# A change to a kernel

A Trainium2 kernel in Tile for eight cores. Each change is traced through the code before it is run; then its result is given, and at the end why.

## The inputs

From the reference program:

~~~python
kernel_name = 'mk_recurrent_d2_jaxref_r8_f25901'
~~~

The reference program's inputs, by name, type and shape, before any split over the cores:

~~~text
L0_attn_hidden_states: bfloat16 [4, 1024, 128]
L0_attn_w_q: bfloat16 [1024, 128]
L0_attn_w_k: bfloat16 [256, 128]
L0_attn_w_v: bfloat16 [256, 128]
L0_attn_w_o: bfloat16 [128, 1024]
L0_attn_w_kgen: bfloat16 [3, 128]
L0_attn_b_kgen: bfloat16 [3]
L0_attn_w_conv: bfloat16 [128, 1, 3]
L0_attn_b_conv: bfloat16 [128]
L0_ffn_Wr: bfloat16 [128, 8]
L0_ffn_br: bfloat16 [8]
L0_ffn_W1: bfloat16 [8, 128, 512]
L0_ffn_b1: bfloat16 [8, 512]
L0_ffn_W2: bfloat16 [8, 512, 128]
L0_ffn_b2: bfloat16 [8, 128]
L1_attn_Wqkv: bfloat16 [1536, 128]
L1_attn_Wo: bfloat16 [128, 512]
L1_ffn_router_w: bfloat16 [128, 16]
L1_ffn_router_b: bfloat16 [16]
L1_ffn_w1: bfloat16 [16, 128, 256]
L1_ffn_b1: bfloat16 [16, 256]
L1_ffn_w2: bfloat16 [16, 256, 128]
L1_ffn_b2: bfloat16 [16, 128]
~~~

## The kernel

This version passes the check below. Parts that the changes do not touch are left out, as marked.

~~~python
import numpy as np
import ml_dtypes
import concourse.bass as bass
import concourse.tile as tile
from concourse import mybir
F32 = mybir.dt.float32
BF = mybir.dt.bfloat16
F16 = mybir.dt.float16
U32 = mybir.dt.uint32
AF = mybir.ActivationFunctionType
ALU = mybir.AluOpType
AX = mybir.AxisListType
ET = mybir.EngineType
# ... lines 14 to 17 left out
def _tables():
    eye = np.eye(128, dtype=np.float32)
    ind = (np.arange(128)[:, None] // 8 == np.arange(16)[None, :]).astype(np.float32)
    pos = np.arange(1024, dtype=np.float32)[:, None]
    div = np.exp(np.arange(0, 64, 2, dtype=np.float32) * np.float32(-np.log(10000.0) / 64))
    ang = pos * div
    pe = np.stack([np.sin(ang), np.cos(ang)], -1).reshape(1024, 64).astype(np.float32)
    peT = pe.reshape(4, 128, 2, 64).transpose(3, 0, 2, 1).reshape(64, 1024)
    pek = np.concatenate([peT, peT], 0)
    peq = np.stack([pek.reshape(128, 4, 2, 128)[:, :, hb].reshape(128, 512) / 8 for hb in range(2)])
    q = np.arange(128)
    masks = []
    for hb in range(2):
        tk = (2 * q[None, :] + np.arange(2)[:, None]).reshape(256)
        m = np.where(tk[None, :] <= 2 * q[:, None] + hb, 0.0, NEG).astype(np.float32)
        wide = np.concatenate([np.zeros((128, 768), np.float32), m], 1)
        mT = m.reshape(128, 2, 128).transpose(2, 1, 0).reshape(128, 256)
        masks.append(np.concatenate([wide, mT], 1))
    return dict(
        bfc=np.concatenate([eye, ind], 1).astype(ml_dtypes.bfloat16),
        idh=eye.astype(np.float16),
        c64=np.full((1, 8192), 64.0, np.float16),
        pek=pek.astype(np.float16),
        peq=peq.astype(np.float16),
        msk=np.stack(masks).astype(ml_dtypes.bfloat16),
    )
def kernel(tc, ins, outs):
    nc = tc.nc
    T = {k: nc.inline_tensor(v, name="tab_" + k) for k, v in _tables().items()}
    pid = nc.partition_id()
    hb = pid % 2
    r0 = (pid // 2) * 2
    with tc.sbuf_pool(name="sb", bufs=1) as sb, tc.sbuf_pool(name="wk", bufs=2) as wk, \
            tc.psum_pool(name="psS", bufs=2) as psS, tc.psum_pool(name="ps1", bufs=1) as ps1, \
            tc.tile_pool(name="dram", bufs=1, space=bass.MemoryType.DRAM) as dr:
        with nc.allow_low_precision(reason="16-bit operands for matmul"):
            _body(tc, nc, ins, outs[0], T, hb, r0, sb, wk, psS, ps1, dr)
def _body(tc, nc, ins, out, T, hb, r0, sb, wk, psS, ps1, dr):
    V, A, G, P, SP = nc.vector, nc.scalar, nc.gpsimd, nc.tensor, nc.sync
    A.preload_act_table_set("natural_log_exp_and_others")
    def S_tile(name="S", shape=(128, 1024), dt=F32):
        return psS.tile(list(shape), dt, name=name, tag="S")
    def mm(shape, dt=F32, name="mm"):
        return ps1.tile(shape, dt, name=name, tag="mm", bufs=2)
    def load(name, shape, src, eng=SP, dt=BF):
        t = sb.tile(shape, dt, name=name)
        eng.dma_start(out=t[:], in_=src)
        return t
    xs = sb.tile([128, 4, 2, 128], BF, name="xs")
    xv = ins["L0_attn_hidden_states"][0].rearrange("(Q p a) e -> p Q a e", Q=4, a=2)
    SP.dma_start(out=xs[:, 0:2], in_=xv[:, 0:2])
    A.dma_start(out=xs[:, 2:4], in_=xv[:, 2:4])
    idh = load("idh", [128, 128], T["idh"][:, :], A, F16)
    bfc = load("bfc", [128, 144], T["bfc"][:, :])
    idb = bfc[:, 0:128]
    ind = bfc[:, 128:144]
    stg = wk.tile([128, 4096], BF, name="stg", tag="E", bufs=4)
    wq_n = stg[:, 0:1024].rearrange("p (c e) -> p c e", c=8)
    A.dma_start(out=wq_n, in_=ins["L0_attn_w_q"][:, :].rearrange("(p c) e -> p c e", c=8))
    wkv_n = stg[:, 1024:1536].rearrange("p (s c e) -> p s c e", s=2, c=2)
    SP.dma_start(out=wkv_n[:, 0], in_=ins["L0_attn_w_k"][:, :].rearrange("(p c) e -> p c e", c=2))
    SP.dma_start(out=wkv_n[:, 1], in_=ins["L0_attn_w_v"][:, :].rearrange("(p c) e -> p c e", c=2))
    wconv = load("wconv", [128, 3], ins["L0_attn_w_conv"][:, :, :].rearrange("e o k -> e (o k)"), A)
    bconv = load("bconv", [128, 1], ins["L0_attn_b_conv"][:].rearrange("(e o) -> e o", o=1), A)
    wkgen = load("wkgen", [128, 3], ins["L0_attn_w_kgen"][:, :].rearrange("k e -> e k"))
    bkgen = load("bkgen", [128, 3], ins["L0_attn_b_kgen"][:].partition_broadcast(128))
    Wr = load("Wr", [128, 8], ins["L0_ffn_Wr"][:, :])
    br = load("br", [128, 8], ins["L0_ffn_br"][:].partition_broadcast(128))
    ones = sb.tile([128, 512], F16, name="ones")
    V.memset(ones[:], 1.0)
    epsb = sb.tile([128, 1], F32, name="epsb")
# ... lines 89 to 96 stand in the diff
    G.memset(xnT[:, 0:1], 0.0)
    G.memset(xnT[:, 1025:1026], 0.0)
    for i in range(6):
        wu = S_tile("wu", [128, 512])
        P.matmul(wu[:], lhsT=ones[:, 0:128], rhs=ones[:], start=True, stop=True)
    def rstd_of(var, n, name):
        t = wk.tile([128, n], F32, name=name + "_l")
        A.activation(t[:], var, AF.Ln, bias=epsb[:])
        r = wk.tile([128, n], F32, name=name + "_r")
        A.activation(r[:], t[:], AF.Exp, scale=-0.5)
        return r
    xn = stg[:, 2048:3072].bitcast(F16).rearrange("p (i e) -> p i e", i=8)
    mv = wk.tile([128, 8, 2], F32, name="mv")
    rss = []
    for h in range(2):
        for i in range(4 * h, 4 * h + 4):
            st = wk.tile([128, 6], F32, name="st", bufs=4)
            V.bn_stats(out=st[:], in_=xs[:, i // 2, i % 2])
            V.bn_aggr(out=mv[:, i], in_=st[:])
        rss.append(rstd_of(mv[:, 4 * h:4 * h + 4, 1], 4, "ln0"))
    wqT = sb.tile([128, 1024], BF, name="wqT")
    wkD = sb.tile([128, 4, 2, 64], BF, name="wkD")
    wvT = sb.tile([128, 256], BF, name="wvT")
    tk = mm([128, 4, 128], BF, name="tk")
    for s in range(2):
        for c in range(2):
            P.transpose(tk[:, 2 * s + c], wkv_n[:, s, c], idb)
    for u in range(2):
        A.copy(out=wkD[:, :, u, :].rearrange("e g (m c) -> e c g m", c=2),
               in_=tk[:, 0:2].rearrange("e c (g m) -> e c g m", g=4))
    for h in range(2):
        for i in range(4 * h, 4 * h + 4):
            V.tensor_scalar(out=xn[:, i], in0=xs[:, i // 2, i % 2], scalar1=mv[:, i, 0:1],
                            scalar2=rss[h][:, i - 4 * h:i - 4 * h + 1], op0=ALU.subtract, op1=ALU.mult)
        tp = S_tile("tpx", [128, 4, 128], F16)
        for a in range(4):
            P.transpose(tp[:, a], xn[:, 4 * h + a], idh[:])
        (V.tensor_copy if h else A.copy)(
            out=xnT[:, 1 + 512 * h:513 + 512 * h].rearrange("e (Q p a) -> e Q a p", Q=2, a=2),
            in_=tp[:].rearrange("e (Q a) p -> e Q a p", Q=2))
    for c0 in range(0, 8, 4):
        tq = mm([128, 4, 128], BF, name="tq")
        for c in range(4):
            P.transpose(tq[:, c], wq_n[:, c0 + c], idb)
        A.copy(out=wqT[:].rearrange("e (p c) -> e c p", c=8)[:, c0:c0 + 4], in_=tq[:])
    A.copy(out=wvT[:].rearrange("e (p c) -> e c p", c=2), in_=tk[:, 2:4])
    wcf = sb.tile([128, 4], F32, name="wcf")
    G.tensor_copy(out=wcf[:, 0:3], in_=wconv[:])
    G.tensor_copy(out=wcf[:, 3:4], in_=bconv[:])
    dg = sb.tile([128, 3, 128], BF, name="dg")
    for j in range(3):
        G.tensor_scalar(out=dg[:, j], in0=idb, scalar1=wcf[:, j:j + 1], scalar2=None, op0=ALU.mult)
    wkr = sb.tile([128, 11], F32, name="wkr")
    G.tensor_copy(out=wkr[:, 0:3], in_=wkgen[:])
    G.tensor_copy(out=wkr[:, 3:11], in_=Wr[:])
    xown = xnT[:, 1:1025].rearrange("e (n b) -> e b n", b=2)[:, bass.ds(hb, 1), :]
    hT = sb.tile([128, 1024], F16, name="hT")
    for h in range(2):
        cp = S_tile("cp", [128, 512])
        for j in range(3):
            P.matmul(cp[:], lhsT=dg[:, j], rhs=xnT[:, 512 * h + j:512 * h + j + 512], start=(j == 0), stop=(j == 2))
        if h == 0:
            A.activation(hT[:, 0:512], cp[:], AF.Identity, bias=wcf[:, 3:4])
        else:
            V.tensor_scalar(out=hT[:, 512:1024], in0=cp[:], scalar1=wcf[:, 3:4], scalar2=None, op0=ALU.add)
    hown = hT[:].rearrange("e (n b) -> e b n", b=2)[:, bass.ds(hb, 1), :]
    cps = mm([128, 1])
    for i in range(8):
        P.matmul(cps[:], lhsT=xn[:, i], rhs=ones[:, 0:1], start=(i == 0), stop=(i == 7))
    ctxb = sb.tile([128, 128], F32, name="ctxb")
    V.tensor_scalar(out=ctxb[:], in0=cps[:].to_broadcast([128, 128]), scalar1=1.0 / 1024, scalar2=None, op0=ALU.mult)
    gps = mm([128, 11])
    P.matmul(gps[:], lhsT=ctxb[:], rhs=wkr[:], start=True, stop=True)
    dyn = sb.tile([128, 3], F32, name="dyn")
    V.tensor_tensor(out=dyn[:], in0=gps[:, 0:3], in1=bkgen[:], op=ALU.add)
    sc = sb.tile([128, 8], F32, name="sc")
    V.tensor_tensor(out=sc[:], in0=gps[:, 3:11], in1=br[:], op=ALU.add)
    A.activation(dyn[:], dyn[:], AF.Exp, scale=-1.0)
    V.tensor_scalar(out=dyn[:], in0=dyn[:], scalar1=1.0, scalar2=None, op0=ALU.add)
    V.reciprocal(out=dyn[:], in_=dyn[:])
    gt = sb.tile([128, 1], F32, name="gt")
    V.tensor_reduce(out=gt[:], in_=dyn[:], axis=AX.X, op=ALU.add)
    gsq = sb.tile([128, 1], F32, name="gsq")
    V.tensor_scalar(out=gsq[:], in0=gt[:], scalar1=gt[:], scalar2=1.0 / 72, op0=ALU.mult, op1=ALU.mult)
    gv = sb.tile([128, 1], F32, name="gv")
    V.tensor_scalar(out=gv[:], in0=gt[:], scalar1=1.0 / (3 * (16.0 + 1e-9)), scalar2=None, op0=ALU.mult)
# ... lines 183 to 208 stand in the diff
    V.max_index(out=i8[:], in_max=m8[:], in_values=sc[:])
    ex = SP.value_load(i8[0:1, 0:1], min_val=0, max_val=7)
    W1s = load("W1s", [128, 512], ins["L0_ffn_W1"][bass.ds(ex, 1)].rearrange("o h f -> (o h) f"))
    W2s = load("W2s", [128, 4, 128], ins["L0_ffn_W2"][bass.ds(ex, 1)].rearrange("o (p c) h -> (o p) c h", c=4))
    b1r = load("b1r", [1, 512], ins["L0_ffn_b1"][bass.ds(ex, 1)])
    b2r = load("b2r", [1, 128], ins["L0_ffn_b2"][bass.ds(ex, 1)])
    stg2 = wk.tile([128, 4096], BF, name="stg2", tag="E", bufs=4)
    wo_n = stg2[:, 0:1024]
    SP.dma_start(out=wo_n, in_=ins["L0_attn_w_o"][:, :])
    wo1_n = stg2[:, 1024:1536]
    SP.dma_start(out=wo1_n, in_=ins["L1_attn_Wo"][:, :])
    wl1 = stg2[:, 1536:3072].rearrange("p (c e) -> p c e", c=12)
    for hh in range(2):
        for q in range(3):
            SP.dma_start(
                out=wl1[64 * hh:64 * hh + 64, 4 * q:4 * q + 4],
                in_=ins["L1_attn_Wqkv"][:, :].rearrange("(x h s d) e -> h s d x e", h=2, s=3, d=64)[hh, q])
    pek = load("pek", [128, 1024], T["pek"][:, :], dt=F16)
    peq = load("peq", [128, 512], T["peq"][bass.ds(hb, 1)].rearrange("o d n -> (o d) n"), dt=F16)
    msk = load("msk", [128, 1280], T["msk"][bass.ds(hb, 1)].rearrange("o d n -> (o d) n"))
    rw = load("rw", [128, 16], ins["L1_ffn_router_w"][:, :])
    rb = load("rb", [1, 16], ins["L1_ffn_router_b"][:].rearrange("(o e) -> o e", o=1))
    b1n = load("b1n", [16, 256], ins["L1_ffn_b1"][:, :])
    b2n = load("b2n", [16, 128], ins["L1_ffn_b2"][:, :])
    w1 = load("w1", [128, 16, 256], ins["L1_ffn_w1"][:, :, :].rearrange("g h i -> h g i"))
    w2 = load("w2", [128, 16, 2, 128], ins["L1_ffn_w2"][:, :, :].rearrange("g (p c) h -> p g c h", c=2))
    sg = sb.tile([128, 512], F32, name="sg")
    g0s = sb.tile([128, 512], F32, name="g0s")
    hm0 = sb.tile([128, 4, 512], F16, name="hm0")
    b1s = sb.tile([128, 4], F32, name="b1s")
    xo = sb.tile([128, 4, 128], BF, name="xo")
    def silu_steps(g, s):
        def a():
            A.activation(s, g, AF.Exp, scale=-1.0)
            V.tensor_scalar(out=s, in0=s, scalar1=1e18, scalar2=None, op0=ALU.min)
        def b():
            A.activation(s, s, AF.Ln, bias=1.0)
        def c():
# ... lines 247 to 295 stand in the diff
    kP = sb.tile([128, 4, 1024], F16, name="kP")
    ka = sb.tile([65, 8, 1024], F16, name="ka")
    SP.dma_start(out=ka[64:65].rearrange("p h n -> p (h n)"), in_=T["c64"][:, :])
    qP = sb.tile([128, 4, 4, 128], F16, name="qP")
    qa = sb.tile([65, 4, 8, 128], F16, name="qa")
# ... lines 301 to 306 stand in the diff
        with tc.collective(replica_groups=RG, shared_outs=[dst], sems=1) as cc:
            (recv,) = cc.sems
# ... lines 309 to 326 stand in the diff
                for i in range(8):
                    P.matmul(dn[:, 2 * hh + u], lhsT=E[:, hh, i, 128 * u:128 * u + 128], rhs=ind, start=(i == 0), stop=(i == 7))
        rr = wk.tile([128, 64], BF, name="rr")
# ... lines 330 to 335 stand in the diff
        W = E[:].bitcast(F16)
# ... lines 337 to 354 stand in the diff
        t = wk.tile([128, 128], F32, name="t0")
        V.tensor_tensor(out=t[:], in0=s0[:], in1=sg[:, 128 * Q:128 * Q + 128], op=ALU.mult)
        V.tensor_tensor(out=x1[:, Q], in0=t[:], in1=xo[:, Q], op=ALU.add)
        st = wk.tile([128, 6], F32, name="st", bufs=4)
        V.bn_stats(out=st[:], in_=x1[:, Q])
        mv2 = wk.tile([128, 2], F32, name="mv2")
        V.bn_aggr(out=mv2[:], in_=st[:])
        ve = wk.tile([128, 1], F32, name="ve")
        G.tensor_scalar(out=ve[:], in0=mv2[:, 1:2], scalar1=1e-5, scalar2=None, op0=ALU.add)
        rs2 = wk.tile([128, 1], F32, name="rs2")
# ... lines 365 to 430 stand in the diff
                for y in range(hs):
                    h = ha + y
                    for kb in range(nb):
                        dg_ = kb >= 2 * Q
                        P.matmul(Sv[:, y * nb + kb], lhsT=ka[:, h, 128 * kb:128 * kb + 128], rhs=qa[:, Q, h],
                                 start=True, stop=not dg_)
                        if dg_:
                            P.matmul(Sv[:, y * nb + kb], lhsT=idb,
                                     rhs=msk[:, 1024 + 128 * (kb - 2 * Q):1152 + 128 * (kb - 2 * Q)], start=False, stop=True)
                E1 = wk.tile([128, 8, 128], F16, name="E1", bufs=3)
                A.activation(E1[:, 0:hs * nb], Sv[:, 0:hs * nb], AF.Exp)
                if hooks:
                    hooks.pop(0)()
                for y in range(hs):
                    h = ha + y
                    for kb in range(nb):
                        P.matmul(av[:, h - h0], lhsT=E1[:, y * nb + kb], rhs=v1[:, kb, h], start=(kb == 0), stop=(kb == nb - 1))
            rc = wk.tile([128, 4], F32, name="rc")
            V.reciprocal(out=rc[:], in_=av[:, :, 64])
            V.tensor_tensor(out=o1[:, h0:h0 + 4], in0=av[:, :, 0:64], in1=rc[:, :, None].to_broadcast([128, 4, 64]), op=ALU.mult)
        t = mm([128, 4, 128], F16, name="ot")
        for x in range(4):
            P.transpose(t[:, x], o1[:, 2 * x:2 * x + 2].rearrange("p h d -> p (h d)"), idh[:])
        oT1 = wk.tile([128, 4, 128], F16, name="oT1")
        V.tensor_copy(out=oT1[:], in_=t[:])
        s1 = sb.tile([128, 128], F32, name="s1_%d" % Q)
        sp = mm([128, 128])
        for x in range(4):
            P.matmul(sp[:], lhsT=oT1[:, x], rhs=wo1T[:, x], start=(x == 0), stop=(x == 3))
        V.tensor_copy(out=s1[:], in_=sp[:])
        return s1
    def l1_router(Q0, n):
        lg = mm([128, n, 16], name="lg")
        for j in range(n):
            P.matmul(lg[:, j], lhsT=xnj[:, Q0 + j], rhs=rw[:], start=True, stop=False)
            P.matmul(lg[:, j], lhsT=ones[0:1, 0:128], rhs=rb[:], start=False, stop=True)
        lgs = wk.tile([128, n, 16], F32, name="lgs%d" % n)
        V.tensor_copy(out=lgs[:], in_=lg[:])
        t8 = wk.tile([128, n, 8], F32, name="t8%d" % n)
        for j in range(n):
# ... lines 471 to 477 stand in the diff
        V.tensor_reduce(out=sm[:], in_=ce[:], axis=AX.X, op=ALU.add)
        V.reciprocal(out=sm[:], in_=sm[:])
        V.tensor_tensor(out=ceh[:, Q0:Q0 + n], in0=ce[:], in1=sm[:, :, None].to_broadcast([128, n, 16]), op=ALU.mult)
# ... lines 481 to 528 stand in the diff
            t = wk.tile([128, 128], F32, name="t0")
            V.tensor_tensor(out=t[:], in0=s1s[j][:], in1=sl[:, 128 * (Q0 + j):128 * (Q0 + j) + 128], op=ALU.mult)
            V.tensor_tensor(out=x2[:, j], in0=t[:], in1=x1[:, Q0 + j], op=ALU.add)
        aot = wk.tile([128, 4096], BF, name="ao%d" % n, tag="E", bufs=4)
        ao = aot[:, 0:1024 * n].rearrange("p (r j e) -> p r j e", r=8, j=n)
        exchange(x2[:].rearrange("p j e -> p (j e)"), aot[:, 0:1024 * n].rearrange("p (r f) -> p r f", r=8))
        k = 0
        for b in range(4):
            for j in range(n):
                (SP if k % 2 == 0 or n > 1 else A).dma_start(
                    out=out[b, 256 * (Q0 + j):256 * (Q0 + j) + 256].rearrange("(p a) e -> p a e", a=2),
# ... lines 540 to 579 stand in the diff
~~~

## The check

Each version is built for the chip and then run in the instruction-level simulator with its race detector on. The run must end, and the outputs must be finite and agree with the reference within bounds. A version can fail by a data race, a semaphore race, a deadlock, NaN or inf, wrong values, a read of memory that it has not written, or a refusal by the build. The simulator fills memory that was never written with NaN and refuses most reads of bytes that still belong to an earlier tile. Tile gives a tile its slot at its first write; tiles of one tag take their slots in the order in which the code first writes them, while other ready work may be reordered; a deadlock over slots is found when the kernel is built.

## Change 1, to the kernel above

~~~diff
--- before.py
+++ after.py
@@ -89,8 +89,6 @@
     V.memset(epsb[:], 1e-5)
     mhalf = sb.tile([128, 1], F32, name="mhalf")
     V.memset(mhalf[:], -0.5)
-    ebase = sb.tile([128, 48], F32, name="ebase")
-    G.memset(ebase[:], float(np.e))
     zer = sb.tile([1, 512], F16, name="zer")
     G.memset(zer[:], 0.0)
     xnT = sb.tile([128, 1026], F16, name="xnT")
@@ -183,26 +181,30 @@
     qT = sb.tile([128, 8, 512], F16, name="qT")
     kT = sb.tile([128, 4, 1024], F16, name="kT")
     va = sb.tile([128, 8, 256], F16, name="va")
-    def qk_proj(g):
-        kp = S_tile("kp") if g == 0 else None
+    def qk_first():
+        kp = S_tile("kp")
         for h in range(2):
-            d = kp[:, 512 * h:512 * h + 512] if g == 0 else mm([128, 512], name="kq")[:]
-            P.matmul(d, lhsT=wkD[:, g].rearrange("e u d -> e (u d)"),
+            P.matmul(kp[:, 512 * h:512 * h + 512], lhsT=wkD[:, 0].rearrange("e u d -> e (u d)"),
                      rhs=hT[:, 512 * h:512 * h + 512], start=True, stop=True)
-            if g:
-                (A.copy if g == 1 else V.tensor_copy)(out=kT[:, g, 512 * h:512 * h + 512], in_=d)
-        if g == 0:
-            A.copy(out=kT[:, g], in_=kp[:])
+        A.copy(out=kT[:, 0], in_=kp[:])
+        qp = S_tile("qp")
         for u in range(2):
-            qp = mm([128, 512], name="kq")
-            P.matmul(qp[:], lhsT=wqT[:, 256 * g + 128 * u:256 * g + 128 * u + 128], rhs=hown, start=True, stop=True)
-            V.tensor_scalar(out=qT[:, 2 * g + u], in0=qp[:], scalar1=gsq[:], scalar2=None, op0=ALU.mult)
-    def v_proj():
-        for g in range(4):
-            vp = mm([128, 2, 256])
-            for u in range(2):
-                P.matmul(vp[:, u], lhsT=hT[:, 2 * g + u::8], rhs=wvT[:], start=True, stop=True)
-            V.tensor_scalar(out=va[:, 2 * g:2 * g + 2], in0=vp[:], scalar1=gv[:], scalar2=None, op0=ALU.mult)
+            P.matmul(qp[:, 512 * u:512 * u + 512], lhsT=wqT[:, 128 * u:128 * u + 128], rhs=hown, start=True, stop=True)
+        V.tensor_scalar(out=qT[:, 0:2], in0=qp[:].rearrange("p (u n) -> p u n", u=2), scalar1=gsq[:], scalar2=None, op0=ALU.mult)
+    def k_piece(g, h):
+        kp = mm([128, 512], name="kq")
+        P.matmul(kp[:], lhsT=wkD[:, g].rearrange("e u d -> e (u d)"),
+                 rhs=hT[:, 512 * h:512 * h + 512], start=True, stop=True)
+        (A.copy if g == 1 else V.tensor_copy)(out=kT[:, g, 512 * h:512 * h + 512], in_=kp[:])
+    def q_piece(g, u):
+        qp = mm([128, 512], name="kq")
+        P.matmul(qp[:], lhsT=wqT[:, 256 * g + 128 * u:256 * g + 128 * u + 128], rhs=hown, start=True, stop=True)
+        V.tensor_scalar(out=qT[:, 2 * g + u], in0=qp[:], scalar1=gsq[:], scalar2=None, op0=ALU.mult)
+    def v_piece(g):
+        vp = mm([128, 2, 256])
+        for u in range(2):
+            P.matmul(vp[:, u], lhsT=hT[:, 2 * g + u::8], rhs=wvT[:], start=True, stop=True)
+        V.tensor_scalar(out=va[:, 2 * g:2 * g + 2], in0=vp[:], scalar1=gv[:], scalar2=None, op0=ALU.mult)
     m8 = sb.tile([128, 8], F32, name="m8")
     V.max(out=m8[:], in_=sc[:])
     i8 = sb.tile([128, 8], U32, name="i8")
@@ -247,49 +249,57 @@
             A.activation(s, s, AF.Exp, scale=-1.0)
             V.tensor_tensor(out=s, in0=g, in1=s, op=ALU.mult)
         return a, b, c
-    def ffn0():
-        b1p = mm([128, 4])
-        for c in range(4):
-            P.matmul(b1p[:, c:c + 1], lhsT=b1r[:, c::4], rhs=ones[0:1, 0:1], start=True, stop=True)
-        V.tensor_copy(out=b1s[:], in_=b1p[:])
-        for c in range(4):
+    def ffn0_pieces():
+        st = {}
+        def bias():
+            b1p = mm([128, 4])
+            for c in range(4):
+                P.matmul(b1p[:, c:c + 1], lhsT=b1r[:, c::4], rhs=ones[0:1, 0:1], start=True, stop=True)
+            V.tensor_copy(out=b1s[:], in_=b1p[:])
+        def up(c):
             fp = mm([128, 512])
             P.matmul(fp[:], lhsT=W1s[:, c::4], rhs=xown, start=True, stop=True)
             V.tensor_scalar(out=hm0[:, c], in0=fp[:], scalar1=b1s[:, c:c + 1], scalar2=0.0, op0=ALU.add, op1=ALU.max)
-        g0 = mm([128, 512])
-        for Q in range(4):
-            gq = g0[:, 128 * Q:128 * Q + 128]
+        def down(Q):
+            if Q % 2 == 0:
+                st["g"] = mm([128, 2, 128])
+            gq = st["g"][:, Q % 2]
             for c in range(4):
                 P.matmul(gq, lhsT=hm0[:, c, 128 * Q:128 * Q + 128], rhs=W2s[:, c], start=(c == 0), stop=False)
             P.matmul(gq, lhsT=ones[0:1, 0:128], rhs=b2r[:], start=False, stop=True)
-        V.tensor_copy(out=g0s[:], in_=g0[:])
-        G.tensor_copy(out=xo[:], in_=xs[:].rearrange("p Q a e -> p Q (a e)").rearrange("p Q (a e) -> p a Q e", a=2)[:, bass.ds(hb, 1)].rearrange("p o Q e -> p (o Q) e"))
+            if Q % 2 == 1:
+                V.tensor_copy(out=g0s[:, 128 * (Q - 1):128 * (Q + 1)], in_=st["g"][:].rearrange("p j e -> p (j e)"))
+        return [bias] + [lambda c=c: up(c) for c in range(4)] + [lambda Q=Q: down(Q) for Q in range(4)]
+    G.tensor_copy(out=xo[:], in_=xs[:].rearrange("p Q a e -> p a Q e")[:, bass.ds(hb, 1)].rearrange("p o Q e -> p (o Q) e"))
     woT = sb.tile([128, 8, 128], BF, name="woT")
     wl1T = sb.tile([128, 3, 4, 128], BF, name="wl1T")
     wo1T = sb.tile([128, 4, 128], BF, name="wo1T")
     b1T = sb.tile([128, 2, 16], F32, name="b1T")
-    def late_weights():
-        for c0 in range(0, 8, 4):
+    def late_pieces():
+        def wo(c0):
             t = mm([128, 4, 128], BF, name="tw")
             for c in range(4):
                 P.transpose(t[:, c], wo_n[:, 128 * (c0 + c):128 * (c0 + c) + 128], idb)
             V.tensor_copy(out=woT[:, c0:c0 + 4], in_=t[:])
-        for s in range(3):
+        def wl(q):
             t = mm([128, 4, 128], BF, name="tw")
             for c in range(4):
-                P.transpose(t[:, c], wl1[:, 4 * s + c], idb)
-            if s == 0:
-                V.tensor_scalar(out=wl1T[:, s], in0=t[:], scalar1=0.125, scalar2=None, op0=ALU.mult)
+                P.transpose(t[:, c], wl1[:, 4 * q + c], idb)
+            if q == 0:
+                V.tensor_scalar(out=wl1T[:, q], in0=t[:], scalar1=0.125, scalar2=None, op0=ALU.mult)
             else:
-                V.tensor_copy(out=wl1T[:, s], in_=t[:])
-        t = mm([128, 4, 128], BF, name="tw")
-        for c in range(4):
-            P.transpose(t[:, c], wo1_n[:, 128 * c:128 * c + 128], idb)
-        V.tensor_copy(out=wo1T[:], in_=t[:])
-        t = mm([128, 2, 16], BF, name="tb")
-        for c in range(2):
-            P.transpose(t[:, c], b1n[:, c::2], idb[0:16, 0:16])
-        V.tensor_copy(out=b1T[:], in_=t[:])
+                V.tensor_copy(out=wl1T[:, q], in_=t[:])
+        def w1o():
+            t = mm([128, 4, 128], BF, name="tw")
+            for c in range(4):
+                P.transpose(t[:, c], wo1_n[:, 128 * c:128 * c + 128], idb)
+            V.tensor_copy(out=wo1T[:], in_=t[:])
+        def b1():
+            t = mm([128, 2, 16], BF, name="tb")
+            for c in range(2):
+                P.transpose(t[:, c], b1n[:, c::2], idb[0:16, 0:16])
+            V.tensor_copy(out=b1T[:], in_=t[:])
+        return [lambda: wo(0), lambda: wo(4), lambda: wl(0), lambda: wl(1), lambda: wl(2), w1o, b1]
     x1 = sb.tile([128, 4, 128], F32, name="x1")
     xnj = sb.tile([128, 4, 128], F16, name="xnj")
     xp = sb.tile([128, 4, 2, 128], F16, name="xp")
@@ -301,6 +311,7 @@
     v1 = sb.tile([128, 8, 8, 65], F16, name="v1")
     G.memset(v1[:, :, :, 64:65], 1.0)
     ceh = sb.tile([128, 4, 16], F16, name="ceh")
+    ceT = sb.tile([16, 4, 128], F16, name="ceT")
     g1 = sb.tile([128, 512], F32, name="g1")
     sl = sb.tile([128, 512], F32, name="sl")
     def exchange(src, dst):
@@ -309,18 +320,21 @@
             inc = cc.remote_dma_broadcast_einops(dst, src, remote_sem=recv, repeat="R p f -> S p R f")
             cc.wait_inc(recv, inc, acquire=[dst])
     oTs = {}
-    def l0_scores(Q, g):
-        E = wk.tile([128, 2, 8, 256], BF, name="E", tag="E", bufs=4)
-        for ip in range(4):
-            S = S_tile()
-            Sv = S[:].rearrange("p (h i q) -> p h i q", h=2, i=2)
-            for i in range(2):
-                for hh in range(2):
-                    P.matmul(Sv[:, hh, i], lhsT=kT[64 * hh:64 * hh + 64, g, 2 * ip + i::8],
-                             rhs=qT[64 * hh:64 * hh + 64, 2 * g:2 * g + 2, 128 * Q:128 * Q + 128], start=True, stop=True)
-            A.activation(E[:, :, 2 * ip:2 * ip + 2, :], Sv, AF.Exp)
-        return E
-    def l0_norm(E):
+    Es, Ws, avs, rbcs, mvs = {}, {}, {}, {}, {}
+    def l0_score(n, ip):
+        Q, g = n // 4, n % 4
+        if ip == 0:
+            Es[n] = wk.tile([128, 2, 8, 256], BF, name="E", tag="E", bufs=4)
+        E = Es[n]
+        S = S_tile()
+        Sv = S[:].rearrange("p (h i q) -> p h i q", h=2, i=2)
+        for i in range(2):
+            for hh in range(2):
+                P.matmul(Sv[:, hh, i], lhsT=kT[64 * hh:64 * hh + 64, g, 2 * ip + i::8],
+                         rhs=qT[64 * hh:64 * hh + 64, 2 * g:2 * g + 2, 128 * Q:128 * Q + 128], start=True, stop=True)
+        A.activation(E[:, :, 2 * ip:2 * ip + 2, :], Sv, AF.Exp)
+    def l0_den(n):
+        E = Es[n]
         dn = ps1.tile([128, 4, 16], F32, name="dn", tag="dt")
         for hh in range(2):
             for u in range(2):
@@ -330,6 +344,10 @@
         V.reciprocal(out=rr[:], in_=dn[:].rearrange("p a c -> p (a c)"))
         rbc = wk.tile([128, 4, 128], BF, name="rbc")
         G.tensor_copy(out=rbc[:].rearrange("p a (c k) -> p (a c) k", k=8), in_=rr[:, :, None].to_broadcast([128, 64, 8]))
+        rbcs[n] = rbc
+    def l0_weight(n):
+        E = Es.pop(n)
+        rbc = rbcs.pop(n)
         rt = ps1.tile([128, 4, 128], BF, name="rt", tag="dt")
         for a in range(4):
             P.transpose(rt[:, a], rbc[:, a], idb)
@@ -337,18 +355,23 @@
         rv = rt[:].rearrange("p (h a) q -> p h (a q)", h=2)[:, :, None, :].to_broadcast([128, 2, 4, 256])
         for k in range(2):
             V.tensor_tensor(out=W[:, :, 4 * k:4 * k + 4], in0=E[:, :, 4 * k:4 * k + 4], in1=rv, op=ALU.mult)
-        return W
-    def l0_av(Q, g, W):
+        Ws[n] = W
+    def l0_av(n, half):
+        Q, g = n // 4, n % 4
         if Q not in oTs:
             oTs[Q] = wk.tile([128, 8, 128], F16, name="oT")
-        av = ps1.tile([128, 256], F32, name="av", tag="av")
-        P.matmul(av[:], lhsT=ones[:, 0:128], rhs=ones[:, 0:256], start=True, stop=True)
-        for i in range(8):
+        W = Ws[n]
+        if half == 0:
+            avs[n] = ps1.tile([128, 256], F32, name="av", tag="av")
+        av = avs[n]
+        for i in range(4 * half, 4 * half + 4):
             for hh in range(2):
                 P.matmul(av[64 * hh:64 * hh + 64, :], lhsT=va[:, i, 64 * g:64 * g + 64], rhs=W[:, hh, i], start=(i == 0), stop=(i == 7))
-        V.tensor_copy(out=oTs[Q][:, 2 * g:2 * g + 2].rearrange("p u q -> p (u q)"), in_=av[:])
+        if half == 1:
+            V.tensor_copy(out=oTs[Q][:, 2 * g:2 * g + 2].rearrange("p u q -> p (u q)"), in_=av[:])
+            Ws.pop(n), avs.pop(n)
     def l0_tail(Q):
-        oT = oTs[Q]
+        oT = oTs.pop(Q)
         s0 = ps1.tile([128, 128], F32, name="s0", tag="av")
         for pr in range(8):
             P.matmul(s0[:], lhsT=oT[:, pr], rhs=woT[:, pr], start=(pr == 0), stop=(pr == 7))
@@ -365,66 +388,74 @@
         G.tensor_tensor(out=rs2[:], in0=ve[:], in1=mhalf[:], op=ALU.pow)
         xn2 = wk.tile([128, 128], F16, name="xn2")
         V.tensor_scalar(out=xn2[:], in0=x1[:, Q], scalar1=mv2[:, 0:1], scalar2=rs2[:], op0=ALU.subtract, op1=ALU.mult)
+        mvs[Q] = xn2
+    def l0_send(Q):
+        xn2 = mvs.pop(Q)
         t = ps1.tile([128, 128], F16, name="tx2", tag="av")
         P.transpose(t[:], xn2[:], idh[:])
         V.tensor_copy(out=xnj[:, Q], in_=t[:])
         allx = wk.tile([128, 8, 128], F16, name="allx")
         exchange(xnj[:, Q], allx[:])
         G.tensor_copy(out=xp[:, Q], in_=allx[:, bass.ds(r0, 2), :])
-    def l1_qkv(Q):
-        pair = xp[:, Q].rearrange("e b k -> e (b k)")
+    def qkv_pieces(Q):
         cols = slice(256 * Q, 256 * Q + 256)
-        for x in range(2):
+        def k(x):
             t = mm([128, 2, 256])
             for y in range(2):
-                P.matmul(t[:, y], lhsT=wl1T[:, 1, 2 * x + y], rhs=pair, start=True, stop=True)
+                P.matmul(t[:, y], lhsT=wl1T[:, 1, 2 * x + y], rhs=xp[:, Q].rearrange("e b k -> e (b k)"), start=True, stop=True)
             V.tensor_tensor(out=kP[:, 2 * x:2 * x + 2, cols], in0=t[:],
                             in1=pek[:, cols][:, None, :].to_broadcast([128, 2, 256]), op=ALU.add)
-        t = mm([128, 4, 128])
-        for y in range(4):
-            P.matmul(t[:, y], lhsT=wl1T[:, 0, y], rhs=xnj[:, Q], start=True, stop=True)
-        V.tensor_tensor(out=qP[:, Q], in0=t[:],
-                        in1=peq[:, 128 * Q:128 * Q + 128][:, None, :].to_broadcast([128, 4, 128]), op=ALU.add)
-        for hh in range(2):
-            SP.dma_start(out=ka[0:64, hh::2, cols], in_=kP[64 * hh:64 * hh + 64, :, cols])
-            SP.dma_start(out=qa[0:64, Q, hh::2], in_=qP[64 * hh:64 * hh + 64, Q])
-        for b in range(2):
+            if x == 1:
+                for hh in range(2):
+                    SP.dma_start(out=ka[0:64, hh::2, cols], in_=kP[64 * hh:64 * hh + 64, :, cols])
+        def q():
+            t = mm([128, 4, 128])
+            for y in range(4):
+                P.matmul(t[:, y], lhsT=wl1T[:, 0, y], rhs=xnj[:, Q], start=True, stop=True)
+            V.tensor_tensor(out=qP[:, Q], in0=t[:],
+                            in1=peq[:, 128 * Q:128 * Q + 128][:, None, :].to_broadcast([128, 4, 128]), op=ALU.add)
+            for hh in range(2):
+                SP.dma_start(out=qa[0:64, Q, hh::2], in_=qP[64 * hh:64 * hh + 64, Q])
+        def v(b):
             t = mm([128, 8, 64])
             P.matmul(t[:], lhsT=xp[:, Q, b], rhs=wl1T[:, 2].rearrange("e x f -> e (x f)"), start=True, stop=True)
             V.tensor_copy(out=v1[:, 2 * Q + b, :, 0:64], in_=t[:])
-    def l1_max(Q):
-        mx = wk.tile([128, 8], F32, name="mx")
+        return [q, lambda: k(0), lambda: k(1), lambda: v(0), lambda: v(1)]
+    def max_pieces(Q):
+        mx = sb.tile([128, 8], F32, name="mx%d" % Q)
         nk = 256 * (Q + 1)
-        for h2 in range(4):
-            for c0 in range(0, nk, 512):
-                n = min(512, nk - c0)
-                last = c0 + n == nk
-                for hh in range(2):
-                    h = 2 * h2 + hh
-                    s = mm([128, 512], name="s1")
-                    P.matmul(s[:, 0:n], lhsT=qP[64 * hh:64 * hh + 64, Q, h2], rhs=kP[64 * hh:64 * hh + 64, h2, c0:c0 + n],
-                             start=True, stop=True)
-                    if last:
-                        jk = wk.tile([128, 512], BF, name="jk")
-                        V.tensor_tensor_reduce(out=jk[:, 0:n], in0=s[:, 0:n], in1=msk[:, 1024 - n:1024], scale=1.0,
-                                               scalar=(mx[:, h:h + 1] if c0 else -3e38), op0=ALU.add, op1=ALU.max,
-                                               accum_out=mx[:, h:h + 1])
-                    else:
-                        V.tensor_reduce(out=mx[:, h:h + 1], in_=s[:, 0:n], axis=AX.X, op=ALU.max)
-        mh = wk.tile([128, 8], F16, name="mh")
-        V.tensor_scalar(out=mh[:], in0=mx[:], scalar1=-1.0 / 64, scalar2=None, op0=ALU.mult)
-        t = mm([8, 128], F16, name="mt")
-        P.transpose(t[:], mh[:], idh[:])
-        mr = wk.tile([8, 128], F16, name="mr")
-        V.tensor_copy(out=mr[:], in_=t[:])
-        SP.dma_start(out=qa[64:65, Q], in_=mr[:])
+        def piece(h2, c0):
+            n = min(512, nk - c0)
+            ss = [mm([128, 512], name="s1") for hh in range(2)]
+            for hh in range(2):
+                P.matmul(ss[hh][:, 0:n], lhsT=qP[64 * hh:64 * hh + 64, Q, h2], rhs=kP[64 * hh:64 * hh + 64, h2, c0:c0 + n],
+                         start=True, stop=True)
+            for hh in range(2):
+                h = 2 * h2 + hh
+                s = ss[hh]
+                if c0 + n == nk:
+                    jk = wk.tile([128, 512], BF, name="jk")
+                    V.tensor_tensor_reduce(out=jk[:, 0:n], in0=s[:, 0:n], in1=msk[:, 1024 - n:1024], scale=1.0,
+                                           scalar=(mx[:, h:h + 1] if c0 else -3e38), op0=ALU.add, op1=ALU.max,
+                                           accum_out=mx[:, h:h + 1])
+                else:
+                    V.tensor_reduce(out=mx[:, h:h + 1], in_=s[:, 0:n], axis=AX.X, op=ALU.max)
+        def rows():
+            mh = wk.tile([128, 8], F16, name="mh")
+            V.tensor_scalar(out=mh[:], in0=mx[:], scalar1=-1.0 / 64, scalar2=None, op0=ALU.mult)
+            t = mm([8, 128], F16, name="mt")
+            P.transpose(t[:], mh[:], idh[:])
+            mr = wk.tile([8, 128], F16, name="mr")
+            V.tensor_copy(out=mr[:], in_=t[:])
+            SP.dma_start(out=qa[64:65, Q], in_=mr[:])
+        return [lambda h2=h2, c0=c0: piece(h2, c0) for h2 in range(4) for c0 in range(0, nk, 512)] + [rows]
     def l1_attn(Q, hooks=()):
         hooks = list(hooks)
         nb = 2 * Q + 2
         hs = max(1, 8 // nb)
         o1 = wk.tile([128, 8, 64], F16, name="o1")
         for h0 in range(0, 8, 4):
-            av = ps1.tile([128, 4, 65], F32, name="av1", tag="av")
+            av = ps1.tile([128, 4, 65], F32, name="av1", tag="mm" if h0 else "av", bufs=2 if h0 else 1)
             for ha in range(h0, h0 + 4, hs):
                 S = S_tile()
                 Sv = S[:].rearrange("p (x q) -> p x q", q=128)
@@ -471,7 +502,7 @@
             V.max(out=t8[:, j], in_=lgs[:, j])
         ce = wk.tile([128, n, 16], F32, name="ce%d" % n)
         V.tensor_tensor(out=ce[:], in0=lgs[:], in1=t8[:, :, 0:1].to_broadcast([128, n, 16]), op=ALU.subtract)
-        G.tensor_tensor(out=ce[:], in0=ebase[:, 0:16 * n].rearrange("p (j x) -> p j x", j=n), in1=ce[:], op=ALU.pow)
+        A.activation(ce[:], ce[:], AF.Exp)
         for j in range(n):
             V.scalar_tensor_tensor(out=ce[:, j], in0=lgs[:, j], scalar=t8[:, j, 3:4], in1=ce[:, j], op0=ALU.is_ge, op1=ALU.mult)
         sm = wk.tile([128, n], F32, name="sm%d" % n)
@@ -481,48 +512,50 @@
         t = mm([16, n, 128], F16, name="ct")
         for j in range(n):
             P.transpose(t[:, j], ceh[:, Q0 + j], idh[:])
-        ceT = wk.tile([16, n, 128], F16, name="ceT%d" % n)
-        V.tensor_copy(out=ceT[:], in_=t[:])
-        cd = dr.tile([16, n * 128], F16, name="cd%d" % n)
-        SP.dma_start(out=cd[:, :], in_=ceT[:].rearrange("e j q -> e (j q)"))
-        cbs = []
-        per = 4096 // (128 * n)
-        for e0 in range(0, 16, per):
-            ne = min(per, 16 - e0)
-            cb = wk.tile([128, 4096], F16, name="cb", tag="E", bufs=4)
-            (SP if len(cbs) % 2 == 0 else G).dma_start(
-                out=cb[:, 0:ne * n * 128],
-                in_=cd[e0:e0 + ne, :].rearrange("e q -> (e q)").partition_broadcast(128))
-            cbs.append(cb)
-        return ceT, cbs, per
-    def l1_ffn(Q0, n, rt):
-        ceT, cbs, per = rt
-        N = 128 * n
-        fa = ps1.tile([128, n, 128], F32, name="fa", tag="dt" if n > 1 else "av")
-        P.matmul(fa[:].rearrange("p j e -> p (j e)"), lhsT=zer[0:1, 0:128], rhs=zer[0:1, 0:N], start=True, stop=False)
-        for j in range(n):
+        V.tensor_copy(out=ceT[:, Q0:Q0 + n], in_=t[:])
+        if n > 1:
+            cd = dr.tile([16, n * 128], F16, name="cd")
+            SP.dma_start(out=cd[:, :], in_=ceT[:, Q0:Q0 + n].rearrange("e j q -> e (j q)"))
+            cbs = []
+            for e0 in range(0, 16, 8):
+                cb = wk.tile([128, 4096], F16, name="cb", tag="E", bufs=4)
+                (SP if e0 == 0 else G).dma_start(out=cb[:, 0:8 * n * 128],
+                                                 in_=cd[e0:e0 + 8, :].rearrange("e q -> (e q)").partition_broadcast(128))
+                cbs.append(cb[:, 0:8 * n * 128].rearrange("p (e q) -> p e q", e=8))
+            return cbs
+        cb = sb.tile([128, 16, 128], F16, name="cb3")
+        for e0 in range(0, 16, 4):
+            t = mm([128, 4, 128], F16, name="cbp")
+            for e in range(4):
+                P.transpose(t[:, e], ceh[:, Q0, e0 + e:e0 + e + 1].to_broadcast([128, 128]), idh[:])
+            V.tensor_copy(out=cb[:, e0:e0 + 4], in_=t[:])
+        return cb
+    def l1_ffn(cbA, cbB):
+        fa = ps1.tile([128, 4, 128], F32, name="fa", tag="dt")
+        P.matmul(fa[:].rearrange("p j e -> p (j e)"), lhsT=zer[0:1, 0:128], rhs=zer[0:1, 0:512], start=True, stop=False)
+        for j in range(4):
             P.matmul(fa[:, j], lhsT=ceT[:, j], rhs=b2n[:], start=False, stop=False)
-        xm = xnj[:, Q0:Q0 + n].rearrange("e j p -> e (j p)")
-        for e0 in range(0, 16, 4 // min(n, 4) if n == 1 else 1):
-            ne = 4 if n == 1 else 1
+        xm = xnj[:].rearrange("e j p -> e (j p)")
+        hgs = []
+        for e in range(16):
+            if e % 4 == 0 and e < 8:
+                hgs.append(wk.tile([128, 4, 2, 512], F16, name="hg", tag="E", bufs=4))
             hp = S_tile("hp")
-            hv = hp[:].rearrange("p (x q) -> p x q", q=128 if n == 1 else 512)
-            hg = wk.tile([128, 2 * ne, N], F16, name="hg%d" % n, tag="hg", bufs=3)
-            for ei in range(ne):
-                for c in range(2):
-                    P.matmul(hv[:, 2 * ei + c, 0:N], lhsT=w1[:, e0 + ei, c::2], rhs=xm, start=True, stop=True)
-            for ei in range(ne):
-                for c in range(2):
-                    A.activation(hg[:, 2 * ei + c], hv[:, 2 * ei + c, 0:N], AF.Gelu, bias=b1T[:, c, e0 + ei:e0 + ei + 1])
-            cb = cbs[e0 // per][:, (e0 % per) * N:(e0 % per + ne) * N].rearrange("p (x q) -> p x q", x=ne)
-            hgv = hg[:].rearrange("p (x c) q -> p x c q", c=2)
-            (G if e0 % 8 in (1, 4, 6) else V).tensor_tensor(out=hgv, in0=hgv, in1=cb[:, :, None, :].to_broadcast([128, ne, 2, N]), op=ALU.mult)
-            for ei in range(ne):
-                for c in range(2):
-                    for j in range(n):
-                        P.matmul(fa[:, j], lhsT=hg[:, 2 * ei + c, 128 * j:128 * j + 128], rhs=w2[:, e0 + ei, c],
-                                 start=False, stop=(e0 + ei == 15 and c == 1 and j == n - 1))
-        V.tensor_copy(out=g1[:, 128 * Q0:128 * Q0 + N], in_=fa[:].rearrange("p j e -> p (j e)"))
+            hv = hp[:].rearrange("p (c q) -> p c q", c=2)
+            hg = hgs[e // 4][:, e % 4] if e < 8 else wk.tile([128, 2, 512], F16, name="hg2", tag="hg", bufs=4)[:]
+            for c in range(2):
+                P.matmul(hv[:, c], lhsT=w1[:, e, c::2], rhs=xm, start=True, stop=True)
+            for c in range(2):
+                A.activation(hg[:, c], hv[:, c], AF.Gelu, bias=b1T[:, c, e:e + 1])
+            (G if e % 2 else V).tensor_tensor(out=hg[:, :, 0:384], in0=hg[:, :, 0:384],
+                                              in1=cbA[e // 8][:, e % 8][:, None, :].to_broadcast([128, 2, 384]), op=ALU.mult)
+            V.tensor_tensor(out=hg[:, :, 384:512], in0=hg[:, :, 384:512],
+                            in1=cbB[:, e][:, None, :].to_broadcast([128, 2, 128]), op=ALU.mult)
+            for c in range(2):
+                for j in range(4):
+                    P.matmul(fa[:, j], lhsT=hg[:, c, 128 * j:128 * j + 128], rhs=w2[:, e, c],
+                             start=False, stop=(e == 15 and c == 1 and j == 3))
+        V.tensor_copy(out=g1[:], in_=fa[:].rearrange("p j e -> p (j e)"))
     def finish(Q0, n, s1s):
         x2 = sb.tile([128, n, 128], BF, name="x2_%d" % n)
         for j in range(n):
@@ -540,40 +573,53 @@
                     in_=ao[:, 2 * b:2 * b + 2, j])
                 k += 1
     with tc.manual_schedule(engines={ET.Activation}):
-        units = [(Q, g) for Q in range(4) for g in range(4)]
-        qk_proj(0)
-        qk_proj(1)
-        ffn0_done = None
-        s0a, s0b, s0c = silu_steps(g0s[:], sg[:])
-        for n, (Q, g) in enumerate(units):
-            if n < 2:
-                pass
-            E = l0_scores(Q, g)
-            if n == 0:
-                v_proj()
-                qk_proj(2)
-            W = l0_norm(E)
-            l0_av(Q, g, W)
-            if n == 0:
-                qk_proj(3)
-                ffn0()
-            if n == 1:
-                late_weights()
-            if n in (1, 2, 3):
-                (s0a, s0b, s0c)[n - 1]()
-            if g == 3:
-                l0_tail(Q)
-            if g == 3 and Q > 0:
-                l1_qkv(Q - 1)
-                l1_max(Q - 1)
-        ra = l1_router(0, 3)
-        rb_ = l1_router(3, 1)
-        s1s = [l1_attn(0), l1_attn(1)]
-        l1_ffn(0, 3, ra)
-        l1_ffn(3, 1, rb_)
-        l1_qkv(3)
-        l1_max(3)
-        s1s.append(l1_attn(2, silu_steps(g1[:], sl[:])))
+        qk_first()
+        for h in range(2):
+            k_piece(1, h)
+        silu0 = silu_steps(g0s[:], sg[:])
+        with tc.manual_schedule(engines={ET.PE}):
+            l0_score(0, 0)
+            fills = [(0, f) for f in [lambda: q_piece(1, 0), lambda: q_piece(1, 1)] + [lambda g=g: v_piece(g) for g in range(4)]]
+            for g in (2, 3):
+                fills += [(0, f) for f in [lambda g=g: k_piece(g, 0), lambda g=g: k_piece(g, 1), lambda g=g: q_piece(g, 0), lambda g=g: q_piece(g, 1)]]
+            fills += [(2, f) for f in ffn0_pieces()]
+            fills += [(3, f) for f in late_pieces()]
+            for Q in (0, 1):
+                fills += [(4 * Q + 9, f) for f in qkv_pieces(Q)]
+                fills += [(4 * Q + 10, f) for f in max_pieces(Q)]
+            for n in range(18):
+                for k in range(4):
+                    t = 4 * n + k + 1
+                    if t < 64:
+                        l0_score(t // 4, t % 4)
+                    if k == 0 and 1 <= n <= 16:
+                        l0_den(n - 1)
+                    if k == 3 and 1 <= n <= 16:
+                        l0_weight(n - 1)
+                    if k in (1, 2) and n >= 2:
+                        l0_av(n - 2, k - 1)
+                    if k == 3 and n >= 5 and n % 4 == 1:
+                        l0_tail((n - 5) // 4)
+                    if k == 3 and n >= 6 and n % 4 == 2:
+                        l0_send((n - 6) // 4)
+                    if (n, k) in ((4, 2), (5, 0), (5, 2)):
+                        silu0[{(4, 2): 0, (5, 0): 1, (5, 2): 2}[n, k]]()
+                    m = 3 if n == 0 else 2 if n == 1 else 1
+                    while m and fills and fills[0][0] <= n:
+                        fills.pop(0)[1]()
+                        m -= 1
+            assert not fills, len(fills)
+        for f in qkv_pieces(2) + max_pieces(2):
+            f()
+        l0_send(3)
+        s1s = [l1_attn(0)]
+        cbA = l1_router(0, 3)
+        s1s.append(l1_attn(1))
+        s1s.append(l1_attn(2))
+        cbB = l1_router(3, 1)
+        for f in qkv_pieces(3) + max_pieces(3):
+            f()
+        l1_ffn(cbA, cbB)
+        s1s.append(l1_attn(3, silu_steps(g1[:], sl[:])))
         finish(0, 3, s1s)
-        s1s3 = l1_attn(3)
-        finish(3, 1, [s1s3])
+        finish(3, 1, s1s[3:])
~~~

### Trace

1. Hunks in order.
 - `ebase` and its memset go.
 - `qk_proj`/`v_proj` become `qk_first`, `k_piece`, `q_piece`, `v_piece` (tags "S" and "mm").
 - `ffn0` and `late_weights` become lists of closures; `g0` is split into two `[128, 2, 128]` tiles; `xo` moves earlier.
 - `ceT` becomes one `sb` tile.
 - The L0 functions are split by unit n, and the dummy matmul in `l0_av` goes.
 - `l1_qkv`/`l1_max` become pieces, with `mx%d` in `sb`.
 - `av1` takes tag "mm" for h0 = 4.
 - The router uses `A.activation(..., AF.Exp)`; for n = 1, broadcast transposes fill `cb3`.
 - `l1_ffn` handles all four blocks at once, with `hg` in tags "E" and "hg".
 - The driver becomes a pipelined loop with PE under `manual_schedule`.

2. `ebase`: its only printed reader was the removed `G.tensor_tensor(... op=ALU.pow)`. `mhalf` stays for `rs2`. The replacement Exp reads `ce` = logits minus maximum, so it is at most 1. This closes.

3. Does every fill run before its reader? Gate 0 holds 2 + 4 + 8 = 14 fills.
 - n = 0 pops three per k. `q_piece(1, 0)`, `q_piece(1, 1)` and `v_piece(0)` go at k = 0, and indices 9-11 at k = 3.
 - `l0_score(1, 0)` is t = 4, at (0, 3), so its q is written. Group 2 is indices 6-9, finished at (0, 3), and its score t = 8 comes at (1, 3).
 - Group 3 ends with indices 12-13 at (1, 0), and its score t = 12 is at (2, 3).
 - All `va` pieces are done at (0, 1), while `l0_av(0, 0)` is at (2, 1).

4. FFN fills: gate 2, one per k. Bias and up(0..2) take n = 2; up(3) and down(0..2) take n = 3; down(3) is at (4, 0). `silu0[0]` is at (4, 2), after both `g0s` halves. Steps b and c follow at (5, 0) and (5, 2), and `l0_tail(0)` reads `sg` at (5, 3). The late pieces run (4, 1) to (5, 3). `wo(0)` and `wo(4)` finish at (4, 2), before `woT` is read.

5. Last fills: `l0_send(0)` is at (6, 3), and `qkv_pieces(0)` starts at n = 9. Its five pieces and five max pieces end at (11, 1). `l0_send(1)` is at (10, 3); Q = 1 starts at n = 13 and ends at (15, 1). The list is empty, so `assert not fills` holds. n = 17 runs `l0_av(15, ...)`, then `l0_tail(3)`. The closures bind `g=g`, `c=c`, `h2=h2, c0=c0`, so no late binding.

6. Can the four "E" slots lock? First writes run stg, stg2, E0, E1, and E2 takes stg's slot at (1, 3). stg's readers (weight transposes, `xn` transposes, `cps`) wait on nothing in the loop. E3 is written at (2, 3), when stg2 is still needed until n = 5; is a slot free? `l0_av(0, 1)` is on PE at (2, 2), so E0's slot comes free. E4 at (3, 3) follows `l0_av(1, 1)` at (3, 2), and the same spacing repeats to E15. Three slots rotate while stg2 lives; no cycle. After E15 come two `cb`, two `hg`, then two `ao`. The four of `l1_ffn` coexist and fit four slots, and `ao` waits only on completed work.

7. PSUM tags: S 2 × 4 KiB, mm 2 banks, dt 1, av 1, eight banks in all.
 - "dt": dn at k = 0 is freed by the reciprocal, rt at k = 3 by the W products, then the next dn. fa comes later.
 - "av": av opens at k = 1 and is copied after k = 2; s0 or tx2 follows at k = 3.
 - "mm": `piece` writes both slots before V reads either, which two slots allow. `st["g"]` spans two consecutive fills with no mm tile between them. `av1` on "mm" is read into `o1` before "ot", which has the other slot.

8. Does dropping the dummy matmul leave av bits stale? Each half has `start=(i == 0)`: hh = 0 covers quadrants 0-1 and hh = 1 quadrants 2-3. The Trainium skill's PSUM page says groups in different quadrants of a bank are independent. Both first matmuls clear their own bits, and every one of the 128 × 256 values is written. Splitting at i = 4 only lets matmuls of other banks in between. This closes.

9. `down(1)` starts a group in the bank holding `down(0)`'s result. That group is complete, and the PSUM page says a start clears bits, not data. `fa` is 4 × 128 × 4 = 2048 B, one bank, opened once by the `zer` matmul of 512 columns; later matmuls have `start=False`. `qp` writes one bank per u and V reads 1024 values, all written.

10. In-place products: W is a bitcast of E at equal offsets and element size, as before. `l0_weight(n-1)` at k = 3 follows `l0_den(n-1)` at k = 0, so PE's E reads are tracked before V overwrites. `Es.pop` drops only the Python name.

11. The new transpose: `ceh[:, Q0, e:e+1].to_broadcast([128, 128])` is a stationary operand of step 0. in.T @ identity gives out[m, q] = ceh[q, e], the row `cb3` needs. Output and input are both F16, 4 × 128 × 2 = 1024 B in one bank, even runs, so elements land as addressed. Step 0 lies inside the weight-load step range of the TensorE page. Whether a builder check objects to it is not printed.

12. `l1_ffn`: `cbA[e // 8][:, e % 8]` is [128, 384], from 8 × 384 = 3072 of 4096 elements. G multiplies columns 0-383 and V 384-511, disjoint and both SBUF. `hgs` exists for e < 8, one tile at e = 0 and one at e = 4, each 4 × 2 × 512 × 2 = 8192 B, equal to an E slot. `ceT[:, 0:3]` and `ceT[:, 3]` are both written before `fa` reads them.

13. Space per partition. Main `sb` bytes:
 - xs 2048, idh/bfc 544, ones/zer 2048, xnT 2052, wqT/wkD/wvT 3584, dg 768, hT 2048, ctxb 512: 13604.
 - qT/kT/va 20480; W1s/W2s/b1r/b2r 3328; pek/peq/msk 5632; w1/w2/b1n/b2n 17152; sg/g0s/hm0/xo 9216; woT/wl1T/wo1T/b1T 6272: 62080.
 - x1/xnj/xp 5120; kP/ka/qP/qa 36864; v1 8320; ceh/ceT 1152; g1/sl 4096; s1 2048; x2 1024; cb3 4096: 62720.
 
 With about 1000 of small tiles, 139404. `wk`: E 32768, hg 8192, oT 4096, allx 4096, E1 6144, rbc/jk/o1/oT1 8192, t0 1024, xn2 512, small about 2500: 67524. Total about 206900, against about 208 KiB. The gap is about 6 KB; the estimate of small tiles would have to triple to close it.

14. Tail order: `l1_attn(2)` needs keys to 768, from qkv 0-2 and `rows`, all issued. `l0_send(3)` precedes router(3, 1) and `qkv_pieces(3)`. `l1_ffn` writes `g1` before the `l1_attn(3)` hooks read it; there are eight exps for three hooks, so `sl` is complete before `finish`. ACT's fixed order puts each exp after PE work that does not depend on a later exp.

15. Nothing printed fails. The riskiest new accesses are E3's slot, closed by `l0_av(0, 1)` at (2, 2) before the score at (2, 3), and the step-0 transpose, closed by its arithmetic though not by a seen builder line. Space is the remaining doubt. The forecast is a pass.

Verdict before the run: it passes the check (chance of passing: 77 in 100).

### Result

The version passed the check.

## Why change 1 passed

A near version read memory that it had not written, or went out of bounds:

~~~text
concourse.bass_interp.WorkerFailure: Worker process crashed during simulation: 1 (exit code 1), 2 (exit code 1), 3 (exit code 1), 4 (exit code 1), 5 (exit code 1), 6 (exit code 1), 7 (exit code 1), 8 (exit code 1)
Worker 1 raised RuntimeError: Attempt to read data for sbuf tensor g0s_337 (id: 67) accessed memory that's uninitialized
(The other workers' errors are in this exception's `raised`, and on stderr.)
~~~

From that version to this one:

~~~diff
--- before.py
+++ after.py
@@ -603,6 +603,6 @@
                     if k == 3 and n >= 6 and n % 4 == 2:
                         l0_send((n - 6) // 4)
-                    if k == 2 and 3 <= n <= 5:
-                        silu0[n - 3]()
+                    if (n, k) in ((4, 2), (5, 0), (5, 2)):
+                        silu0[{(4, 2): 0, (5, 0): 1, (5, 2): 2}[n, k]]()
                     m = 3 if n == 0 else 2 if n == 1 else 1
                     while m and fills and fills[0][0] <= n:
~~~

The riskiest place is the first read of `g0s`, `A.activation(s, g, AF.Exp, scale=-1.0)` in `silu0[0]`. The code decides it: Tile orders a read only after writes issued earlier in the trace, so both `V.tensor_copy(out=g0s[:, 128 * (Q - 1):128 * (Q + 1)], ...)` must be called first.

The 14 gate-0 fills end at (1, 0). From n = 2 one fill runs per k: bias (2, 0), up(0) to up(2) at (2, 1) to (2, 3), up(3) at (3, 0), down(0) to down(2) at (3, 1) to (3, 3), down(3) at (4, 0). The halves of `g0s` are therefore written at (3, 2) and (4, 0). `(n, k) in ((4, 2), (5, 0), (5, 2))` calls the step two slots after the second, and the last one before `l0_tail(0)` at (5, 3).

The near version called `silu0[n - 3]()` at k == 2, so the first step came at (3, 2). There it stands before the fill loop of the same trip, so down(1) had not run and none of the 512 columns was written. The message names `g0s_337` as uninitialized; that Exp is the reader that fits. In the earlier kernel `ffn0()` ran whole at n == 0, and the steps began at n == 1.

On a chip. No chip run of this version is shown, and a pass in the simulator leaves that open.

The trace in hindsight. The forecast was right. One step is partly false: step 12 says that G multiplies columns 0-383, but `(G if e % 2 else V)` gives them to G only for odd e and to V for even e. The two column ranges are disjoint either way, so its conclusion stands. Step 4 decided it: it put down(3) at (4, 0) and `silu0[0]` at (4, 2), "after both `g0s` halves", which the near run's message confirms as the critical order. Step 15 ranked other accesses as riskier and left this one out. The result settles two open doubts: the builder accepts the operand of step 11, whose check was not printed, and the space of step 13, where the small tiles were estimated, fits.

To carry over. When a block is cut into closures popped one per loop slot, count the slot of the last write of each result, and see whether its first reader is called in a later slot, or in the same slot below the pop.
